# A change to a kernel

A Trainium2 kernel in raw Bass. Each change is traced through the code before it is run; then its result is given, and at the end why.

## The inputs

From the reference program:

~~~python
kernel_name = 'mk_flamingo_gated_d1_seqx_r4_c88f54'
~~~

The reference program's inputs, by name, type and shape:

~~~text
x: float32 [32, 112, 256]
ctx_1024: float32 [32, 375, 256]
g_xattn: float32 [1]
g_ffn: float32 [1]
L0_xattn_Wq: float32 [256, 256]
L0_xattn_bq: float32 [256]
L0_xattn_Wk: float32 [256, 256]
L0_xattn_bk: float32 [256]
L0_xattn_Wv: float32 [256, 256]
L0_xattn_bv: float32 [256]
L0_xattn_Wo: float32 [256, 256]
L0_xattn_bo: float32 [256]
L0_xattn_w1: float32 [64, 3]
L0_xattn_b1: float32 [64]
L0_xattn_w2: float32 [64, 64]
L0_xattn_b2: float32 [64]
L0_xattn_w3: float32 [1, 64]
L0_xattn_b3: float32 [1]
L0_ffn_w_gate: float32 [1024, 256]
L0_ffn_w_up: float32 [1024, 256]
L0_ffn_w_down: float32 [256, 1024]
~~~

## The kernel

This version passes the check below. Parts that the changes do not touch are left out, as marked.

~~~python
import math
from contextlib import ExitStack
import concourse.bass as bass
from concourse import mybir
F32 = mybir.dt.float32
BF16 = mybir.dt.bfloat16
ALU = mybir.AluOpType
ACT = mybir.ActivationFunctionType
AX = mybir.AxisListType
B, SQ, SK, D = 32, 112, 375, 256
H, DK = 16, 16
P = 128
C = D // P
HG = P // DK
KC = 3
KR = P
KEYS = [min(KR, SK - c * KR) for c in range(KC)]
SKP = KC * KR
VW = 32
F = 1024
FC = F // P
DH = 64
LOG_T_MIN, LOG_T_MAX = math.log(0.1), math.log(10.0)
EPS = 1e-5
ROUND = 1.5 * 2.0 ** 23
FLT_MAX = 3.4028234663852886e38
PARTS = 3
K_STACK = [0, 1, 2, 0, 1, 0]
STACK = len(K_STACK) * DK
MROW = STACK
SLOTS = 8
RING = 4
KRING = 6
CRING = 6
VRING = 3
SRING = 8
K_AHEAD = 2
Q_AHEAD = 2
V_LAG = 2
BACK = 26
O_LAG = 4
P_LAG = 5
LN_GROUPS = [(0, 1), (1, 4), (4, 10)]
HOMED = 4
LN2 = math.log(2.0)
TILES = B * SQ // P
GROUP = 2
EARLY_TILES = 22
EARLY_GROUPS = EARLY_TILES // GROUP
HRING, XRING = 3, 6
XSC_MIN = 1e-5 * math.sqrt(EPS)
GROUPS = TILES // GROUP
TAIL = SLOTS * B + 2
def gated_block(nc, x_d, ctx_d, cst, out_d):
    qbounce = nc.dram_tensor("qbounce", (KRING, PARTS, DK * H, SQ), BF16).ap()
    x2_d = nc.dram_tensor("x2_dram", (B, SQ, D), F32).ap()
# ... lines 57 to 59 left out
    with es:
        def sb(name, shape, dt=F32):
            return es.enter_context(nc.sbuf_tensor(name, shape, dt))
        def ps(name, shape, dt=F32):
            return es.enter_context(nc.psum_tensor(name, shape, dt))
        def sem(name):
            return es.enter_context(nc.semaphore(name))
        wq, wk, wv, wo = (sb(f"w{n}_sb", [P, C, D]) for n in "qkvo")
        bq, bk = sb("bq_sb", [P, C]), sb("bk_sb", [P, C])
# ... lines 69 to 72 left out
        gx, tg, ln2 = sb("gx_sb", [P, 1]), sb("tg_sb", [P, 1]), sb("ln2_sb", [P, 1])
        ident, identb = sb("ident_sb", [P, P]), sb("identb_sb", [P, P], BF16)
        hmask = sb("hmask_sb", [P, HG])
        st1, mv = sb("st1", [SQ, B, 6]), sb("mv", [SQ, B, 2])
        rstd, vpe, sdev = sb("rstd", [SQ, B]), sb("vpe", [P, B]), sb("sdev", [P, B])
        ctxt = sb("ctxt", [P, CRING, C, SK])
        xn, xnt = sb("xn", [SQ, D]), sb("xnt", [P, C, SQ])
        kp, qp = sb("kp", [P, 2, C, PARTS, SK], BF16), sb("qp", [P, 2, PARTS, C, SQ], BF16)
        kf, qf = sb("kf", [P, C, SK]), sb("qf", [P, C, SQ])
        room = sb("kst", [P, KRING * H * SKP // 2])
        stacks = room.ap().bitcast(BF16).rearrange("p (i h k) -> p i h k", i=KRING, h=H)
        kst = [stacks[0:MROW + PARTS, i] for i in range(KRING)]
# ... lines 85 to 99 left out
        rl, on, onn, ong = sb("rl", [SQ, H]), sb("on", [SQ, D]), sb("onn", [SQ, D]), sb("ong", [SQ, D])
# ... lines 101 to 103 left out
        LN_REST = LN_GROUPS[-1][1]
        PAIRS = (B - LN_REST) // 2
        x_in_pt = pt[0:SQ, :, :, :].rearrange("s a c q -> s (a c q)")
        passing = [x2[:, :, :], xt[0:SQ, :, :], xm[:, :, :]]
        def x_row(b):
            return x_in_pt[:, b * D:(b + 1) * D]
        FW = D * F // P
        gf, tgf, tgd = sb("gf_sb", [P, 1]), sb("tgf", [P, 1]), sb("tgd", [P, 1])
# ... lines 112 to 127 left out
        def roomy(ring, elements, bf16=False):
            first = room_at[0]
            each = elements // 2 if bf16 else elements
            room_at[0] = first + ring * each
            view = room.ap().bitcast(BF16) if bf16 else room.ap()
            scale = 2 if bf16 else 1
            return [view[:, scale * (first + i * each):scale * (first + (i + 1) * each)] for i in range(ring)]
# ... lines 135 to 137 left out
        def need(k):
            return (P * k + P - 1) // SQ
        def xqt(k):
            slot = k % EARLY_TILES
            home, at = (in_kp, slot) if slot < 17 else (in_kf, slot - 17)
            return home[:, at * D:(at + 1) * D].rearrange("p (c r) -> p c r", c=C)
        p_s = [ps(f"p_s{i}", [P, 2, 512]) for i in range(2)]
        p_t = [ps(f"p_t{i}", [P, 512]) for i in range(2)]
        p_o = ps("p_o", [P, 512])
        p_m = ps("p_m", [P, 512])
        RIDE, RIDE_H, RIDE_G = SK, H // 4 * SQ, H // 4 * SQ + 2 * H
# ... lines 149 to 154 left out
        OT_AT, XT_AT = 2, 0
        V_AT = {6: (0, V_LAG), 7: (1, V_LAG), 0: (2, V_LAG + 1)}
        V_COPY_AT = {7: (0, V_LAG), 0: (1, V_LAG + 1), 1: (2, V_LAG + 1)}
# ... lines 158 to 161 left out
        def st_home(r, i):
            return p_s[1][:, i, :] if r + BACK >= TAIL and r % 2 == 1 else p_t[i][:, :]
        def ride_of(t, m5):
            return last_ride if m5 == B - 1 else ride[t % 2]
        def p_xq(i):
            home = p_s[0].ap().bitcast(BF16).rearrange("p b k -> p (b k)") if i < EARLY_GROUPS else p_t[1].ap().bitcast(BF16)
            return home[:, 0:GROUP * D].rearrange("p (g c r) -> p g c r", g=GROUP, c=C)
        s_wk, s_wq, s_w = sem("s_k_weights"), sem("s_q_weights"), sem("s_weights")
        s_bk, s_k = sem("s_k_bias"), sem("s_ident")
# ... lines 171 to 173 left out
        s_kd = sem("s_k0_split_chain")
# ... lines 175 to 177 left out
        s_ctx = [sem(f"s_ctx{i}") for i in range(CRING)]
        s_pre, s_ln, s_lnq = sem("s_setup_dve"), sem("s_ln_dve"), sem("s_ln_sqrt")
        s_prp, s_pra = sem("s_setup_pool"), sem("s_setup_act")
        s_xn, s_xt, s_xtc = sem("s_xn"), sem("s_xt"), sem("s_xt_copied")
        s_kmm, s_kc, s_kx, s_kp2 = (sem(f"s_k_{i}") for i in ("projected", "copied", "split_chain", "split"))
        s_qmm, s_qc, s_qs, s_qx, s_qp2 = (sem(f"s_q_{i}") for i in ("projected", "copied", "summed", "split_chain", "split"))
        s_vmm, s_vc = sem("s_v_projected"), sem("s_v_copied")
        s_kst = [sem(f"s_kstack{i}") for i in range(KRING)]
# ... lines 186 to 195 left out
        s_gfl, s_abs, s_tot, s_tn, s_scl, s_wqx, s_fw = (sem(f"s_f_{i}") for i in (
            "gate_loaded", "abs_sums", "total", "totals_chain", "scaled", "levels_chain", "levels"))
# ... lines 198 to 206 left out
        WEIGHTS = 11
        PRP_ONES, PRP_ROWS, PRP_LN2, PRP_VA = 1, 3, 4, 4 + VRING
        WQ, IDB, TGBO, W1B = 2, 3, 4, 7
        WRAW_AT, ABS_AT, TOT_AT, VA_AT = (5, -4, 1), (11, 5, 8), 12, 17
        SCALE_AT, LEVELS_AT, SCALED = (16, 13, 14), (19, 14, 16), (3, 1, 2)
        PAIR_AT, PAIR_BN, PAIR_AGGR, ROWS_AT = 2, 6, 7, 9
        TN_TOT, TN_SCALE, TN_TGD = 2, 3, 4
        LN_DONE = 4 * len(LN_GROUPS)
        LN_VPE, LN_ALL = LN_DONE + 1, LN_DONE + 2
        LN_AT, LN_SQRT_AT, LN_RSTD_AT = (None, -15, -7), (None, -15, -7), (None, -15, -7)
        REST_VAR, REST_SQRT, REST_RSTD = PAIR_AT + 3 * PAIRS + 3, PAIR_AT + 3 * PAIRS + 4, PAIR_AT + 3 * PAIRS + 6
        def ln_group(x):
            return next(i for i, (first, end) in enumerate(LN_GROUPS) if first <= x < end)
        def pair_at(t, lag):
            j, off = divmod(t - PAIR_AT - lag, 3)
            return j if off == 0 and 0 <= j < PAIRS else None
        def count(per_batch, n, extra=0):
            return per_batch * n + extra
        def ring_count(per_use, n, ring):
            return per_use * (n // ring + 1)
        ORDER = ["V2", "Q", "K0", "OP", "K1", "OB", "V0", "V1"]
        OF = {"Q": Q_AHEAD, "V0": -V_LAG, "V1": -V_LAG, "V2": -V_LAG - 1, "OP": -P_LAG, "K0": K_AHEAD, "K1": K_AHEAD, "OB": -O_LAG}
        def active(piece, n):
            return 0 <= n + OF[piece] < B
        def emptied(piece, n):
            b = n + OF[piece]
            return {
                "Q": (s_qc, count(1, b, 1)),
                "V0": (s_vc, count(3, b, 1)), "V1": (s_vc, count(3, b, 2)), "V2": (s_vc, count(3, b, 3)),
                "K0": (s_kc, count(2, b, 1)), "K1": (s_kc, count(2, b, 2)),
                "OB": (s_on, count(1, b, 1)), "OP": (s_x2, count(1, b, 1)),
            }[piece]
        def before(piece, n):
            at = ORDER.index(piece)
            while n >= -K_AHEAD:
                at -= 1
                if at < 0:
                    n, at = n - 1, SLOTS - 1
                if n >= -K_AHEAD and active(ORDER[at], n):
                    return emptied(ORDER[at], n)
            return None
        def pair_of(n):
            return n % 2 == 0 and 2 <= n <= B
        BETWEEN = {SLOTS * (B + 3) + 4: 0, SLOTS * (B + 3) + 7: 1, SLOTS * (B + 4) + 2: 2, SLOTS * (B + 4) + 3: 3, SLOTS * (B + 4) + 7: 4, SLOTS * (B + 5) + 6: 5}
        X_AT, SQ_AT = TAIL, 7
        VAR_AT, SQRT_AT, RSTD_AT, RSTD_LATE = SLOTS * B + 6, SLOTS * B + 7, SLOTS * (B + 3) + 2, 18
        LATE_AT = {8: EARLY_GROUPS, 11: EARLY_GROUPS + 1, 14: EARLY_GROUPS + 2}
        def group_at(t, lag):
            i, odd = divmod(t - X_AT - lag, 2)
            return i if odd == 0 and 0 <= i < EARLY_GROUPS else None
        def timeline(slot, tile):
            for t in range(-SLOTS * K_AHEAD, SLOTS * (B + P_LAG + 1) + 7):
                slot(t)
                if t in BETWEEN:
                    tile(BETWEEN[t])
            for s in range(len(BETWEEN), TILES + 6):
                tile(s)
        block = es.enter_context(nc.Block())
        @block.sync
        def _(sp):
            def load_ctx(b):
                sp.dma_start(ctxt[:, b % CRING], ctx_d[b].rearrange("(c p) k -> p c k", p=P)).then_inc(s_ctx[b % CRING], 16)
            def load_xa(b):
                sp.dma_start(xa[:, b % 2, :], x_d[b]).then_inc(s_xa[b % 2], 16)
            def load_w(dst, name, done):
                sp.dma_start(dst[:, :, :], cst[name].rearrange("(c p) o -> p c o", p=P)).then_inc(done, 16)
            def load_x(i):
                first, end = LN_GROUPS[i]
                sp.dma_start(x_in_pt[:, first * D:end * D].rearrange("s (b d) -> s b d", d=D), x_d[first:end].rearrange("b s d -> s b d")).then_inc(s_xs[i], 16)
# ... lines 276 to 281 left out
            load_ctx(2)
            def load_pair(j):
                if j >= len(passing):
                    sp.wait_ge(s_pbn, count(1, j - len(passing), 1))
                b = LN_REST + 2 * j
                sp.dma_start(passing[j % len(passing)], x_d[b:b + 2].rearrange("b s d -> s b d")).then_inc(s_xp[j % len(passing)], 16)
            def stack_k(f, c):
                sp.wait_ge(s_kp2, count(2, f, c + 1))
                for i, part in enumerate(K_STACK):
                    dst = kst[f % KRING][i * DK:(i + 1) * DK].rearrange("d (h c) k -> d h c k", c=C)[:, :, c, 0:SK]
                    sp.dma_start(dst, kp[:, f % 2, c, part, :]).then_inc(s_kst[f % KRING], 16)
            def bounce_q(f):
                sp.wait_ge(s_qp2, count(1, f, 1))
                sp.dma_start(qbounce[f % KRING].rearrange("r (p c) q -> p r (c q)", c=C),
                             qp[:, f % 2].rearrange("p r c q -> p r (c q)")).then_inc(s_qd, 16)
            def load_group(i):
                if i >= 2:
                    sp.wait_ge(s_gx, count(4, i - 2, 1))
                for g in range(GROUP):
                    k = GROUP * i + g
                    sp.dma_start(xl[:, i % 2, g, :], x2_rows[P * k:P * (k + 1)]).then_inc(s_gl[i % 2], 16)
            def slot(t):
# ... lines 304 to 307 left out
                        sp.wait_ge(s_vmm, count(3, n + 3 - CRING, 3))
                    load_ctx(n + 3)
                if p == 3 and 0 <= n - 1 < B:
                    b = n - 1
                    sp.wait_ge(s_mtc, count(1, b, 1))
                    sp.dma_start(qst[b % KRING][MROW:MROW + PARTS], nmt[:, :]).then_inc(s_mrow, 16)
                if p == 4 and 0 <= f < B:
                    bounce_q(f)
                if p == 5 and HOMED <= n + 4 < B:
                    sp.wait_ge(s_xn, count(1, n + 4 - 2, 1))
                    load_xa(n + 4)
                if p == 5 and 0 <= n - 4 < B:
                    m = n - 4
# ... lines 321 to 323 left out
                        sp.wait_ge(s_pbn, PAIRS - 2)
                    sp.dma_start(xm[:, m % 2, :], x_d[m]).then_inc(s_xm[m % 2], 16)
                if p == 5 and 0 <= n - P_LAG < B:
                    m5 = n - P_LAG
                    sp.wait_ge(s_x2, count(1, m5, 1))
                    sp.dma_start(x2_d[m5], x2[:, m5 % 2, :]).then_inc(s_x2d[m5 % 2], 16)
                if p == 6 and 0 <= f < B:
                    if f >= KRING:
                        sp.wait_ge(s_st, count(2 * SLOTS, f - KRING, 2 * SLOTS))
                    stack_k(f, 0)
                if p == 0 and 0 <= n + 1 < B:
                    stack_k(n + 1, 1)
                if p == 7 and 0 <= f < B:
                    sp.wait_ge(s_qd, count(16, f, 16))
                    for row, first in ((0, 0), (3, 1), (5, 2)):
                        src = qbounce[f % KRING][first:PARTS].rearrange("r (d h) q -> (r d) (h q)", d=DK)
                        dst = qst[f % KRING][row * DK:(row + PARTS - first) * DK].rearrange("p h q -> p (h q)")
                        sp.dma_start(dst, src).then_inc(s_qst[f % KRING], 16)
                for i, name in enumerate(("wgt", "wut", "wdt")):
                    if t == WRAW_AT[i]:
                        if i == 0:
                            sp.wait_ge(s_xn, HOMED)
                            sp.wait_ge(s_ln, LN_DONE - 3)
                        sp.dma_start(wraw[i], cst[name].rearrange("(c p) o -> p c o", p=P)).then_inc(s_wl[i], 16)
                j = pair_at(t, 0)
                if j is not None:
                    load_pair(j)
                if 1 <= t - ROWS_AT + 1 < KRING:
                    if t == ROWS_AT:
                        sp.wait_ge(s_prp, PRP_ROWS)
                    sp.dma_start(kst[t - ROWS_AT + 1][MROW:MROW + PARTS], kst[0][MROW:MROW + PARTS]).then_inc(s_ones, 16)
                b = n - P_LAG - 1
                if p == 6 and 0 <= b < B:
# ... lines 357 to 386 left out
        @block.gpsimd
        def _(pool):
            nc.gpsimd.memset(ones, 1.0).then_inc(s_prp, 1)
            pool.wait_ge(s_prp, PRP_ONES)
            nc.gpsimd.memset(stacks[0:MROW + PARTS, :, :, SK:SKP].rearrange("p i h k -> p (i h) k"), 0.0).then_inc(s_prp, 1)
            pool.wait_ge(s_prp, PRP_ONES + 1)
            nc.gpsimd.memset(kst[0][MROW:MROW + PARTS, :, 0:SK], 1.0).then_inc(s_prp, 1)
            pool.wait_ge(s_prp, PRP_ROWS)
            nc.gpsimd.memset(ln2[:, :], LN2).then_inc(s_prp, 1)
            pool.wait_ge(s_prp, PRP_LN2)
            def split_k(b, c):
                pool.wait_ge(s_kc, count(2, b, c + 1))
                if b >= 2:
                    pool.wait_ge(s_kst[(b - 2) % KRING], ring_count(192, b - 2, KRING))
                hi, mid, lo = (kp[:, b % 2, c, i] for i in range(PARTS))
                done = count(6, b, 3 * c) if b == 0 else count(6, b, 3 * c - 3)
                nc.gpsimd.tensor_scalar(hi, kf[:, c], 1.0, 0.0, ALU.mult, ALU.add).then_inc(s_kx, 1)
                pool.wait_ge(s_kx, done + 1)
                nc.gpsimd.tensor_tensor(kf[:, c], kf[:, c], hi, ALU.subtract).then_inc(s_kx, 1)
                pool.wait_ge(s_kx, done + 2)
                nc.gpsimd.tensor_scalar(mid, kf[:, c], 1.0, 0.0, ALU.mult, ALU.add).then_inc(s_kx, 1)
                pool.wait_ge(s_kx, done + 3)
                nc.gpsimd.tensor_tensor(lo, kf[:, c], mid, ALU.subtract).then_inc(s_kp2, 1)
            def split_q(b):
                pool.wait_ge(s_qc, count(1, b, 1))
# ... lines 412 to 417 left out
                pool.wait_ge(s_qs, count(1, b, 1))
                nc.gpsimd.tensor_tensor(qf[:, :, :], qf[:, :, :], hi, ALU.subtract).then_inc(s_qx, 1)
                pool.wait_ge(s_qx, done + 2)
                nc.gpsimd.tensor_scalar(mid, qf[:, :, :], 1.0, 0.0, ALU.mult, ALU.add).then_inc(s_qx, 1)
# ... lines 422 to 424 left out
            def slot(t):
# ... lines 426 to 457 left out
                if p == 2 and pair_of(n):
# ... lines 459 to 461 left out
                    def upto(i):
                        pool.wait_ge(s_fx, 9 * (j - 1) + i)
# ... lines 464 to 468 left out
                    nc.gpsimd.tensor_scalar(fe[:, :], me, even / odd, 0.0, ALU.mult, ALU.add).then_inc(s_fx, 1)
                    nc.gpsimd.tensor_tensor(fb[:, :], me, mo, ALU.subtract).then_inc(s_fx, 1)
                    upto(1)
                    nc.gpsimd.tensor_tensor(fa[:, :], fe[:, :], mo, ALU.add).then_inc(s_fx, 1)
                    upto(3)
                    nc.gpsimd.tensor_scalar(fe[:, :], fb[:, :], even * odd / SK, 0.0, ALU.mult, ALU.add).then_inc(s_fx, 1)
                    nc.gpsimd.tensor_tensor(fc[:, :], ve, vo, ALU.add).then_inc(s_fx, 1)
                    nc.gpsimd.tensor_tensor(prod[:, :, :], sumq[:, t0:t0 + 2, :], sumk[:, t0:t0 + 2, :], ALU.mult).then_inc(s_fx, 1)
# ... lines 477 to 484 left out
                    j = n // 2
                    pool.wait_ge(s_fr, j)
                    nc.gpsimd.tensor_tensor(fd[:, :], fa[:, :], fa[:, :], ALU.mult).then_inc(s_feat, 1)
                    pool.wait_ge(s_feat, 2 * j - 1)
                    pool.wait_ge(s_fx, 9 * j)
                    nc.gpsimd.tensor_tensor(fd[:, :], fd[:, :], fc[:, :], ALU.mult).then_inc(s_feat, 1)
                if p == 5 and 0 < n + 3 < B:
                    x = n + 3
                    pool.wait_ge(s_ln, LN_ALL if x >= LN_REST else 4 * ln_group(x) + 4)
                    pool.wait_ge(s_xt, count(1, x))
                    if x >= HOMED:
                        pool.wait_ge(s_xa[x % 2], ring_count(16, x - HOMED, 2))
                    nc.gpsimd.tensor_scalar(xn[:, :], xa[:, x % 2, :] if x >= HOMED else x_row(x), mv[:, x, 0:1], rstd[:, x:x + 1], ALU.subtract, ALU.mult).then_inc(s_xn, 1)
                if p == 4 and 0 <= n + K_AHEAD < B:
                    split_k(n + K_AHEAD, 0)
# ... lines 500 to 534 left out
        def _(dve):
            steps = [0]
            def chain(ins, done, at):
                steps[0] += 1
                ins.then_inc(done, 1)
                dve.wait_ge(done, at)
            def ln_stats(i):
                first, end = LN_GROUPS[i]
                dve.wait_ge(s_xs[i], 16)
                for b in range(first, end):
                    last = nc.vector.bn_stats(st1[:, b], x_row(b))
                chain(last, s_ln, count(4, i, 1))
                for b in range(first, end):
                    last = nc.vector.bn_aggr(mv[:, b], st1[:, b])
                chain(last, s_ln, count(4, i, 2))
                chain(nc.vector.tensor_scalar(vpe[0:SQ, first:end], mv[:, first:end, 1], EPS, None, ALU.add), s_ln, count(4, i, 3))
            def ln_rstd(i):
                first, end = LN_GROUPS[i]
                dve.wait_ge(s_lnq, i + 1)
                chain(nc.vector.reciprocal(rstd[:, first:end], sdev[0:SQ, first:end]), s_ln, count(4, i, 4))
# ... lines 555 to 559 left out
            chain(nc.vector.tensor_scalar(bq[:, :], bq[:, :], 0.25, None, ALU.mult), s_pre, WQ)
            def split_first_q():
                lo, mid, hi = (qp[:, 0, i] for i in range(PARTS))
                chain(nc.vector.tensor_copy(hi, qf[:, :, :]), s_qx, 1)
                dve.wait_ge(s_qs, 1)
                chain(nc.vector.tensor_tensor(qf[:, :, :], qf[:, :, :], hi, ALU.subtract), s_qx, 2)
                chain(nc.vector.tensor_copy(mid, qf[:, :, :]), s_qx, 3)
                nc.vector.tensor_tensor(lo, qf[:, :, :], mid, ALU.subtract).then_inc(s_qp2, 1)
            def split_first_k():
                hi, mid, lo = (kp[:, 0, 1, i] for i in range(PARTS))
                dve.wait_ge(s_kc, 2)
                chain(nc.vector.tensor_copy(hi, kf[:, 1]), s_kd, 1)
                chain(nc.vector.tensor_tensor(kf[:, 1], kf[:, 1], hi, ALU.subtract), s_kd, 2)
                chain(nc.vector.tensor_copy(mid, kf[:, 1]), s_kd, 3)
                dve.wait_ge(s_kp2, 1)
                nc.vector.tensor_tensor(lo, kf[:, 1], mid, ALU.subtract).then_inc(s_kp2, 1)
            def setup(t):
                for i in range(1, len(LN_GROUPS)):
                    if t == LN_AT[i]:
                        ln_stats(i)
                    if t == LN_RSTD_AT[i]:
                        ln_rstd(i)
                if t == -11:
                    split_first_k()
                if t == -6:
                    dve.wait_ge(s_k, 16)
                    chain(nc.vector.tensor_copy(identb[:, :], ident[:, :]), s_pre, IDB)
                if t == 13:
                    dve.wait_ge(s_w, 16 * WEIGHTS)
# ... lines 589 to 593 left out
                if j is not None:
                    b = LN_REST + 2 * j
                    dve.wait_ge(s_xp[j % len(passing)], ring_count(16, j, len(passing)))
                    for i in range(2):
                        last = nc.vector.bn_stats(st1[:, b + i], passing[j % len(passing)][:, i, :])
# ... lines 599 to 612 left out
            def slot(t):
                n, p = divmod(t, SLOTS)
                m, m5 = n - O_LAG, n - P_LAG
                def copy_v(b, ch):
                    if ch == 0 and b == 0:
                        dve.wait_ge(s_prp, PRP_VA)
                    if ch == 0 and b >= VRING:
                        dve.wait_ge(s_pv, count(4, b - VRING, 4))
                    dve.wait_ge(s_vmm, count(3, b, ch + 1))
                    nc.vector.tensor_tensor(va[b % VRING][0:KEYS[ch], ch, :, 0:DK], p_m[0:KEYS[ch], 0:D].rearrange("k (h d) -> k h d", d=DK),
                                            bv[0:KEYS[ch], :].rearrange("k (h d) -> k h d", d=DK), ALU.add).then_inc(s_vc, 1)
                i = group_at(t, 4)
                if i is not None:
# ... lines 626 to 630 left out
                if p == 2 and 0 <= n + Q_AHEAD < B:
                    b = n + Q_AHEAD
                    dve.wait_ge(s_qmm, count(1, b, 1))
                    if b > 0:
                        dve.wait_ge(s_qp2, count(1, b))
                    nc.vector.tensor_tensor(qf[:, :, :], p_m[:, 0:C * SQ].rearrange("p (c q) -> p c q", c=C),
                                            bq[:, :].unsqueeze(2).to_broadcast([P, C, SQ]), ALU.add).then_inc(s_qc, 1)
                    dve.wait_ge(s_qc, count(1, b, 1))
                    nc.vector.tensor_reduce(sumq[:, b % SRING, :], qf[:, :, :], axis=AX.X, op=ALU.add).then_inc(s_qs, 1)
                    if b == 0:
                        split_first_q()
                if p == 4 and 0 <= m5 < B:
                    dve.wait_ge(s_op, count(1, m5, 1))
                    dve.wait_ge(s_xb, count(1, m5, 1))
                    if m5 >= 2:
                        dve.wait_ge(s_x2d[m5 % 2], ring_count(16, m5 - 2, 2))
                    nc.vector.scalar_tensor_tensor(out=x2[:, m5 % 2, :], in0=p_m[0:SQ, 0:D], scalar=tg[0:SQ, 0:1], in1=xm[:, m5 % 2, :],
                                                   op0=ALU.mult, op1=ALU.add).then_inc(s_x2, 1)
                if p == 6 and 0 <= m < B:
                    ob = p_m[0:SQ, 0:H * VW].rearrange("q (h v) -> q h v", v=VW)
                    dve.wait_ge(s_ob, count(1, m, 1))
                    nc.vector.reciprocal(rl[:, :], ob[:, :, DK]).then_inc(s_rl, 1)
                    dve.wait_ge(s_rl, count(1, m, 1))
                    if m > 0:
                        dve.wait_ge(s_ong, count(1, m))
                    nc.vector.tensor_tensor(on[:, :].rearrange("q (h d) -> q h d", d=DK), ob[:, :, 0:DK],
                                            rl[:, :].unsqueeze(2).to_broadcast([SQ, H, DK]), ALU.mult).then_inc(s_on, 1)
                if p == 4 and pair_of(n):
                    j = n // 2
# ... lines 660 to 714 left out
            def rows_var(first, end, j):
                dve.wait_ge(s_ag, end)
                nc.vector.tensor_scalar(vpe2[:, first:end], mv2[:, first:end, 1], EPS, None, ALU.add).then_inc(s_ln2, 1)
            def rows_scale(first, end, j):
                dve.wait_ge(s_sq2, j + 1)
                nc.vector.reciprocal(rstd2[:, first:end], sdev2[:, first:end]).then_inc(s_ln2, 1)
                dve.wait_ge(s_ln2, count(3, j, 2))
                dve.wait_ge(s_gx, count(4, end // GROUP))
                nc.vector.tensor_tensor(rstd2[:, first:end], rstd2[:, first:end], xsc[:, first:end], ALU.mult).then_inc(s_ln2, 1)
                dve.wait_ge(s_ln2, count(3, j, 3))
                nc.vector.tensor_scalar(gsc[:, first:end], rstd2[:, first:end], wtot[:, 0:1], None, ALU.mult).then_inc(s_gs, 1)
                nc.vector.tensor_scalar(usc[:, first:end], rstd2[:, first:end], wtot[:, 1:2], None, ALU.mult).then_inc(s_gs, 1)
# ... lines 727 to 744 left out
            def quant_group(i):
                dve.wait_ge(s_gr, count(1, i, 1))
                if i == 0:
                    dve.wait_ge(s_qd, 16 * B)
                if i >= 2:
                    dve.wait_ge(s_gt, count(1, i - 2, 1))
                nc.vector.tensor_scalar(fxq[:, i % 2], fxn[:, i % 2], -ROUND, 127.0, ALU.add, ALU.min).then_inc(s_gq, 1)
            def copy_group(i):
                dve.wait_ge(s_gt, count(1, i, 1))
                if i == 0:
                    dve.wait_ge(s_kp2, count(2, B - 1, 2))
                    for b in (B - 2, B - 1):
                        dve.wait_ge(s_kst[b % KRING], ring_count(192, b, KRING))
                for g in range(GROUP):
                    k = GROUP * i + g
                    if k >= EARLY_TILES:
                        dve.wait_ge(s_u, count(1, k - EARLY_TILES, 1))
                    last = nc.vector.tensor_copy(xqt(k), p_xq(i)[:, g])
                last.then_inc(s_gc, 1)
# ... lines 764 to 800 left out
        def _(act):
            def load_w(dst, name, done):
                act.dma_start(dst[:, :, :], cst[name].rearrange("(c p) o -> p c o", p=P)).then_inc(done, 16)
            def load(dst, name, done):
                act.dma_start(dst[:, :], cst[name]).then_inc(done, 16)
            def root(first, end):
                nc.scalar.activation(sdev[0:SQ, first:end], vpe[0:SQ, first:end], ACT.Sqrt).then_inc(s_lnq, 1)
            load_w(wk, "wkt", s_wk)
            load_w(wq, "wqt", s_wq)
            load(bq, "bq", s_wq)
            load(bk, "bk", s_bk)
            act.wait_ge(s_ln, 3)
            root(*LN_GROUPS[0])
            load(gx, "gx", s_gfl)
            load(gf, "gf", s_gfl)
            def slot(t):
                n, p = divmod(t, SLOTS)
                m, f = n - O_LAG, n + K_AHEAD
                for i in range(1, len(LN_GROUPS)):
                    if t == LN_SQRT_AT[i]:
                        act.wait_ge(s_ln, count(4, i, 3))
                        root(*LN_GROUPS[i])
                if t == 0:
                    act.wait_ge(s_gfl, 32)
                    nc.scalar.activation(tg[:, :], gx[:, :], ACT.Tanh).then_inc(s_pra, 1)
                    nc.scalar.activation(tgf[:, :], gf[:, :], ACT.Tanh).then_inc(s_pra, 1)
                if t == -9:
                    for dst, name in ((w2t, "w2t"), (w3b, "w3b"), (b1, "b1"), (b2, "b2"), (b3, "b3"), (hmask, "hmask")):
                        load(dst, name, s_w)
                if t == 1:
                    load_w(wv, "wvt", s_w)
                if t == 2:
                    load(bv, "bv", s_w)
# ... lines 834 to 839 left out
                if p in (3, 5) and 0 <= f < B:
                    c = (p - 3) // 2
                    if f == 0 and c == 0:
                        act.wait_ge(s_bk, 16)
                    act.wait_ge(s_kmm, count(2, f, c + 1))
                    if f > 0:
                        act.wait_ge(s_kp2, count(2, f - 1, c + 1))
                    nc.scalar.activation(kf[:, c], p_m[:, 0:SK], ACT.Identity, bias=bk[:, c:c + 1],
                                         accum_out=sumk[:, f % SRING, c:c + 1]).then_inc(s_kc, 1)
                if p == 7 and pair_of(n):
                    act.wait_ge(s_h2, n // 2)
                    if n > 2:
                        act.wait_ge(s_h3, n // 2 - 1)
                    nc.scalar.activation(hid2[:, :], t_h2, ACT.Gelu, bias=b2[:, 0:1]).then_inc(s_g2, 1)
                if t == REST_SQRT:
                    act.wait_ge(s_ln, LN_VPE)
                    root(LN_REST, B)
                if t == SQRT_AT:
                    act.wait_ge(s_ln2, 1)
                    nc.scalar.activation(sdev2[:, 0:EARLY_TILES], vpe2[:, 0:EARLY_TILES], ACT.Sqrt).then_inc(s_sq2, 1)
                for i in range(3):
# ... lines 861 to 863 left out
                    if t == SCALE_AT[i]:
                        act.wait_ge(s_tn, TN_SCALE)
                        nc.scalar.activation(wraw[i], wraw[i], ACT.Copy, scale=wscale[:, i:i + 1], bias=ROUND).then_inc(s_scl, 1)
                if p == 0 and pair_of(n - 1):
                    act.wait_ge(s_h3, (n - 1) // 2)
# ... lines 869 to 922 left out
            def round_group(i):
                act.wait_ge(s_gx, count(4, i, 4))
                for g in range(GROUP):
                    k = GROUP * i + g
                    last = nc.scalar.activation(fxn[:, i % 2, g], fxn[:, i % 2, g], ACT.Copy, scale=xinv[:, k:k + 1], bias=ROUND)
                last.then_inc(s_gr, 1)
            def tile(s):
# ... lines 930 to 937 left out
                if 0 <= n < TILES:
                    act.wait_ge(s_hinv, count(1, n, 1))
                    if n >= HRING:
                        act.wait_ge(s_hq, count(1, n - HRING, 1))
                    nc.scalar.activation(hr[n % HRING], hh[n % 2], ACT.Copy, scale=hinv[:, n:n + 1], bias=ROUND).then_inc(s_hr, 1)
                n = s - 3
                if 0 <= n < TILES:
# ... lines 945 to 951 left out
                    act.wait_ge(s_ln2, 4)
                    nc.scalar.activation(sdev2[:, EARLY_TILES:TILES], vpe2[:, EARLY_TILES:TILES], ACT.Sqrt).then_inc(s_sq2, 1)
            timeline(slot, tile)
        @block.tensor
        def _(pe):
            pe.wait_ge(s_prp, PRP_ONES)
            for _ in range(14):
                nc.tensor.matmul(p_t[0][:, 0:P], ones, ones, start=True, stop=True)
            def take(piece, n):
                free = before(piece, n)
                if free is not None:
                    pe.wait_ge(*free)
            def slot(t):
                n, p = divmod(t, SLOTS)
                m, m5, f = n - O_LAG, n - P_LAG, n + K_AHEAD
                mm = nc.tensor.matmul
                if t >= 2:
                    pe.wait_ge(s_e1, min(t - 1, SLOTS * B))
                if p == OT_AT and 0 <= m5 < B:
# ... lines 971 to 978 left out
                if p == XT_AT and 0 <= n + Q_AHEAD < B:
# ... lines 980 to 982 left out
                    else:
                        pe.wait_ge(s_xtc, count(1, x))
                    pe.wait_ge(s_xn, count(1, x, 1))
                    for c in range(C):
                        last = nc.tensor.transpose(ride[t % 2][:, c, :], xn[:, c * P:(c + 1) * P], ident[0:SQ, 0:SQ])
                    last.then_inc(s_xt, 1)
                if 0 <= t < SLOTS * B:
                    if p == 0:
                        pe.wait_ge(s_kst[n % KRING], ring_count(192, n, KRING))
                        pe.wait_ge(s_qst[n % KRING], ring_count(48, n, KRING))
                    for i in range(2):
                        h = 2 * p + i
                        last = mm(p_s[t % 2][0:SQ, i, 0:SK], qst[n % KRING][0:STACK, h, :], kst[n % KRING][0:STACK, h, 0:SK], start=True, stop=True)
# ... lines 996 to 1059 left out
                if p == 3 and active("OP", n):
                    take("OP", n)
                    pe.wait_ge(s_otc, count(1, m5, 1))
                    for k in range(C):
                        last = mm(p_m[0:SQ, 0:D], ot[:, k, :], wo[:, k, :], start=(k == 0), stop=(k == C - 1))
                    last.then_inc(s_op, 1)
                if p in (2, 4) and active("K0", n):
                    c = (p - 2) // 2
                    take(f"K{c}", n)
                    if c == 0:
                        if f == 0:
                            pe.wait_ge(s_wk, 16)
                        pe.wait_ge(s_ctx[f % CRING], ring_count(16, f, CRING))
                    for k in range(C):
                        last = mm(p_m[:, 0:SK], wk[:, k, c * P:(c + 1) * P], ctxt[:, f % CRING, k, :], start=(k == 0), stop=(k == C - 1))
                    last.then_inc(s_kmm, 1)
                if p == 5 and active("OB", n):
                    take("OB", n)
# ... lines 1078 to 1085 left out
                if 0 <= r < SLOTS * B:
                    nr, pr = divmod(r, SLOTS)
                    if pr == 0:
                        pe.wait_ge(s_mrow, count(16, nr, 16))
                        if nr == 0:
                            pe.wait_ge(s_prp, PRP_ROWS)
                            pe.wait_ge(s_ones, 16 * (KRING - 1))
                            pe.wait_ge(s_tn, 1)
# ... lines 1094 to 1116 left out
            def transpose_group(i):
                pe.wait_ge(s_gq, count(1, i, 1))
                if i > 0:
                    pe.wait_ge(s_gc, count(1, i))
                for g in range(GROUP):
                    for c in range(C):
                        last = nc.tensor.transpose(p_xq(i)[:, g, c, :], fxq[:, i % 2, g, c * P:(c + 1) * P], identb[:, :])
                last.then_inc(s_gt, 1)
            def product(dst, wm, n):
                for hf in range(2):
                    for k in range(C):
                        last = nc.tensor.matmul(dst[:, hf, :], xqt(n)[:, k, :], wq8[wm][:, k * F + hf * 512:k * F + (hf + 1) * 512],
                                                start=(k == 0), stop=(k == C - 1))
                return last
# ... lines 1131 to 1173 left out
def kernel(x, ctx_1024, g_xattn, g_ffn, L0_xattn_Wq, L0_xattn_bq, L0_xattn_Wk, L0_xattn_bk, L0_xattn_Wv, L0_xattn_bv,
# ... lines 1175 to 1179 left out
    def rows(a, n=P):
        a = np.asarray(a).reshape(-1)
        return np.broadcast_to(a, (n, a.size))
    def by_tile(w):
        w = np.asarray(w)
        return w.reshape(HG, C, DK, -1).transpose(1, 2, 0, 3).reshape(D, -1)
    arrays = {
# ... lines 1187 to 1196 left out
        "ident": np.eye(P, dtype=np.float32), "hmask": np.tile(np.eye(HG, dtype=np.float32), (DK, 1)),
# ... lines 1198 to 1200 left out
    aps = {k[:-5]: nc.dram_tensor(k, a.shape, mybir.dt.from_np(a.dtype), kind="ExternalInput").ap() for k, a in arrays.items()}
    out = nc.dram_tensor("out_dram", (B, SQ, D), F32, kind="ExternalOutput").ap()
# ... lines 1203 to 1205 left out
~~~

## The check

Each version is built for the chip and then run in the instruction-level simulator with its race detector on. The run must end, and the outputs must be finite and agree with the reference within bounds. A version can fail by a data race, a semaphore race, a deadlock, NaN or inf, wrong values, a read of memory that it has not written, or a refusal by the build. The simulator fills memory that was never written with NaN and refuses most reads of bytes that still belong to an earlier tile.

## Change 1, to the kernel above

~~~diff
--- before.py
+++ after.py
@@ -24,6 +24,7 @@
 EPS = 1e-5
 ROUND = 1.5 * 2.0 ** 23
 FLT_MAX = 3.4028234663852886e38
+TWO_ONES = 1.0 + 0x3F80 / 2.0 ** 23
 PARTS = 3
 K_STACK = [0, 1, 2, 0, 1, 0]
 STACK = len(K_STACK) * DK
@@ -213,7 +214,8 @@
         TN_TOT, TN_SCALE, TN_TGD = 2, 3, 4
         LN_DONE = 4 * len(LN_GROUPS)
         LN_VPE, LN_ALL = LN_DONE + 1, LN_DONE + 2
-        LN_AT, LN_SQRT_AT, LN_RSTD_AT = (None, -15, -7), (None, -15, -7), (None, -15, -7)
+        LN_AT, LN_SQRT_AT, LN_RSTD_AT = (None, -16, -6), (None, -13, -4), (None, -16, -4)
+        FIRST_STACK, X2_AT = -10, -8
         REST_VAR, REST_SQRT, REST_RSTD = PAIR_AT + 3 * PAIRS + 3, PAIR_AT + 3 * PAIRS + 4, PAIR_AT + 3 * PAIRS + 6
         def ln_group(x):
             return next(i for i, (first, end) in enumerate(LN_GROUPS) if first <= x < end)
@@ -226,6 +228,9 @@
             return per_use * (n // ring + 1)
         ORDER = ["V2", "Q", "K0", "OP", "K1", "OB", "V0", "V1"]
         OF = {"Q": Q_AHEAD, "V0": -V_LAG, "V1": -V_LAG, "V2": -V_LAG - 1, "OP": -P_LAG, "K0": K_AHEAD, "K1": K_AHEAD, "OB": -O_LAG}
+        FIRST, FIRST_KEYS = 2, {-16: (0, 0), -8: (0, 1), -6: (1, 0), -4: (1, 1)}
+        def k_home(f, c):
+            return p_t[c] if f < FIRST else p_m
         def active(piece, n):
             return 0 <= n + OF[piece] < B
         def emptied(piece, n):
@@ -242,7 +247,7 @@
                 at -= 1
                 if at < 0:
                     n, at = n - 1, SLOTS - 1
-                if n >= -K_AHEAD and active(ORDER[at], n):
+                if n >= -K_AHEAD and active(ORDER[at], n) and not (ORDER[at] in ("K0", "K1") and n + K_AHEAD < FIRST):
                     return emptied(ORDER[at], n)
             return None
         def pair_of(n):
@@ -285,6 +290,14 @@
                     sp.wait_ge(s_pbn, count(1, j - len(passing), 1))
                 b = LN_REST + 2 * j
                 sp.dma_start(passing[j % len(passing)], x_d[b:b + 2].rearrange("b s d -> s b d")).then_inc(s_xp[j % len(passing)], 16)
+            def stack_first():
+                for i, part in sorted(enumerate(K_STACK), key=lambda s: s[1]):
+                    if i == part:
+                        sp.wait_ge(*((s_kx, 1), (s_kx, 3), (s_kp2, 1))[part])
+                    if i == 1:
+                        bounce_q(0)
+                    dst = kst[0][i * DK:(i + 1) * DK].rearrange("d (h c) k -> d h c k", c=C)[:, :, 0, 0:SK]
+                    sp.dma_start(dst, kp[:, 0, 0, part, :]).then_inc(s_kst[0], 16)
             def stack_k(f, c):
                 sp.wait_ge(s_kp2, count(2, f, c + 1))
                 for i, part in enumerate(K_STACK):
@@ -311,7 +324,7 @@
                     b = n - 1
                     sp.wait_ge(s_mtc, count(1, b, 1))
                     sp.dma_start(qst[b % KRING][MROW:MROW + PARTS], nmt[:, :]).then_inc(s_mrow, 16)
-                if p == 4 and 0 <= f < B:
+                if p == 4 and 0 < f < B:
                     bounce_q(f)
                 if p == 5 and HOMED <= n + 4 < B:
                     sp.wait_ge(s_xn, count(1, n + 4 - 2, 1))
@@ -327,11 +340,13 @@
                     m5 = n - P_LAG
                     sp.wait_ge(s_x2, count(1, m5, 1))
                     sp.dma_start(x2_d[m5], x2[:, m5 % 2, :]).then_inc(s_x2d[m5 % 2], 16)
-                if p == 6 and 0 <= f < B:
+                if t == FIRST_STACK:
+                    stack_first()
+                if p == 6 and 0 < f < B:
                     if f >= KRING:
                         sp.wait_ge(s_st, count(2 * SLOTS, f - KRING, 2 * SLOTS))
                     stack_k(f, 0)
-                if p == 0 and 0 <= n + 1 < B:
+                if p == 0 and 0 < n + 1 < B:
                     stack_k(n + 1, 1)
                 if p == 7 and 0 <= f < B:
                     sp.wait_ge(s_qd, count(16, f, 16))
@@ -390,12 +405,14 @@
             pool.wait_ge(s_prp, PRP_ONES)
             nc.gpsimd.memset(stacks[0:MROW + PARTS, :, :, SK:SKP].rearrange("p i h k -> p (i h) k"), 0.0).then_inc(s_prp, 1)
             pool.wait_ge(s_prp, PRP_ONES + 1)
-            nc.gpsimd.memset(kst[0][MROW:MROW + PARTS, :, 0:SK], 1.0).then_inc(s_prp, 1)
+            nc.gpsimd.memset(room[MROW:MROW + PARTS, 0:H * SKP // 2], TWO_ONES).then_inc(s_prp, 1)
             pool.wait_ge(s_prp, PRP_ROWS)
             nc.gpsimd.memset(ln2[:, :], LN2).then_inc(s_prp, 1)
             pool.wait_ge(s_prp, PRP_LN2)
             def split_k(b, c):
                 pool.wait_ge(s_kc, count(2, b, c + 1))
+                if b == 1 and c == 0:
+                    pool.wait_ge(s_kp2, 2)
                 if b >= 2:
                     pool.wait_ge(s_kst[(b - 2) % KRING], ring_count(192, b - 2, KRING))
                 hi, mid, lo = (kp[:, b % 2, c, i] for i in range(PARTS))
@@ -488,7 +505,7 @@
                     pool.wait_ge(s_feat, 2 * j - 1)
                     pool.wait_ge(s_fx, 9 * j)
                     nc.gpsimd.tensor_tensor(fd[:, :], fd[:, :], fc[:, :], ALU.mult).then_inc(s_feat, 1)
-                if p == 5 and 0 < n + 3 < B:
+                if (p == 5 and n >= 0 or t == X2_AT) and 1 < n + 3 < B:
                     x = n + 3
                     pool.wait_ge(s_ln, LN_ALL if x >= LN_REST else 4 * ln_group(x) + 4)
                     pool.wait_ge(s_xt, count(1, x))
@@ -579,7 +596,11 @@
                         ln_stats(i)
                     if t == LN_RSTD_AT[i]:
                         ln_rstd(i)
-                if t == -11:
+                if t == -16:
+                    dve.wait_ge(s_xt, 1)
+                    nc.vector.tensor_scalar(xn[:, :], x_row(1), mv[:, 1, 0:1], rstd[:, 1:2], ALU.subtract, ALU.mult).then_inc(s_xn, 1)
+                if t == -8:
+                    split_first_q()
                     split_first_k()
                 if t == -6:
                     dve.wait_ge(s_k, 16)
@@ -637,8 +658,6 @@
                                             bq[:, :].unsqueeze(2).to_broadcast([P, C, SQ]), ALU.add).then_inc(s_qc, 1)
                     dve.wait_ge(s_qc, count(1, b, 1))
                     nc.vector.tensor_reduce(sumq[:, b % SRING, :], qf[:, :, :], axis=AX.X, op=ALU.add).then_inc(s_qs, 1)
-                    if b == 0:
-                        split_first_q()
                 if p == 4 and 0 <= m5 < B:
                     dve.wait_ge(s_op, count(1, m5, 1))
                     dve.wait_ge(s_xb, count(1, m5, 1))
@@ -805,26 +824,30 @@
                 act.dma_start(dst[:, :], cst[name]).then_inc(done, 16)
             def root(first, end):
                 nc.scalar.activation(sdev[0:SQ, first:end], vpe[0:SQ, first:end], ACT.Sqrt).then_inc(s_lnq, 1)
+            def stack_first():
+                for i, part in sorted(enumerate(K_STACK), key=lambda s: s[1]):
+                    if i == part:
+                        act.wait_ge(*((s_kd, 1), (s_kd, 3), (s_kp2, 2))[part])
+                    dst = kst[0][i * DK:(i + 1) * DK].rearrange("d (h c) k -> d h c k", c=C)[:, :, 1, 0:SK]
+                    act.dma_start(dst, kp[:, 0, 1, part, :]).then_inc(s_kst[0], 16)
             load_w(wk, "wkt", s_wk)
+            load(bk, "bk", s_bk)
             load_w(wq, "wqt", s_wq)
             load(bq, "bq", s_wq)
-            load(bk, "bk", s_bk)
             act.wait_ge(s_ln, 3)
             root(*LN_GROUPS[0])
-            load(gx, "gx", s_gfl)
-            load(gf, "gf", s_gfl)
             def slot(t):
                 n, p = divmod(t, SLOTS)
                 m, f = n - O_LAG, n + K_AHEAD
-                for i in range(1, len(LN_GROUPS)):
-                    if t == LN_SQRT_AT[i]:
-                        act.wait_ge(s_ln, count(4, i, 3))
-                        root(*LN_GROUPS[i])
+                if t == FIRST_STACK:
+                    stack_first()
                 if t == 0:
                     act.wait_ge(s_gfl, 32)
                     nc.scalar.activation(tg[:, :], gx[:, :], ACT.Tanh).then_inc(s_pra, 1)
                     nc.scalar.activation(tgf[:, :], gf[:, :], ACT.Tanh).then_inc(s_pra, 1)
-                if t == -9:
+                if t == -2:
+                    load(gx, "gx", s_gfl)
+                    load(gf, "gf", s_gfl)
                     for dst, name in ((w2t, "w2t"), (w3b, "w3b"), (b1, "b1"), (b2, "b2"), (b3, "b3"), (hmask, "hmask")):
                         load(dst, name, s_w)
                 if t == 1:
@@ -844,8 +867,12 @@
                     act.wait_ge(s_kmm, count(2, f, c + 1))
                     if f > 0:
                         act.wait_ge(s_kp2, count(2, f - 1, c + 1))
-                    nc.scalar.activation(kf[:, c], p_m[:, 0:SK], ACT.Identity, bias=bk[:, c:c + 1],
+                    nc.scalar.activation(kf[:, c], k_home(f, c)[:, 0:SK], ACT.Identity, bias=bk[:, c:c + 1],
                                          accum_out=sumk[:, f % SRING, c:c + 1]).then_inc(s_kc, 1)
+                for i in range(1, len(LN_GROUPS)):
+                    if t == LN_SQRT_AT[i]:
+                        act.wait_ge(s_ln, count(4, i, 3))
+                        root(*LN_GROUPS[i])
                 if p == 7 and pair_of(n):
                     act.wait_ge(s_h2, n // 2)
                     if n > 2:
@@ -955,12 +982,22 @@
         @block.tensor
         def _(pe):
             pe.wait_ge(s_prp, PRP_ONES)
-            for _ in range(14):
+            for _ in range(9):
                 nc.tensor.matmul(p_t[0][:, 0:P], ones, ones, start=True, stop=True)
             def take(piece, n):
                 free = before(piece, n)
                 if free is not None:
                     pe.wait_ge(*free)
+            def first_key(f, c):
+                if f == 0 and c == 0:
+                    pe.wait_ge(s_wk, 16)
+                if c == 0:
+                    pe.wait_ge(s_ctx[f], 16)
+                if f > 0:
+                    pe.wait_ge(s_kc, count(2, f - 1, c + 1))
+                for k in range(C):
+                    last = nc.tensor.matmul(p_t[c][:, 0:SK], wk[:, k, c * P:(c + 1) * P], ctxt[:, f, k, :], start=(k == 0), stop=(k == C - 1))
+                last.then_inc(s_kmm, 1)
             def slot(t):
                 n, p = divmod(t, SLOTS)
                 m, m5, f = n - O_LAG, n - P_LAG, n + K_AHEAD
@@ -986,6 +1023,8 @@
                     for c in range(C):
                         last = nc.tensor.transpose(ride[t % 2][:, c, :], xn[:, c * P:(c + 1) * P], ident[0:SQ, 0:SQ])
                     last.then_inc(s_xt, 1)
+                    if t in FIRST_KEYS:
+                        first_key(*FIRST_KEYS[t])
                 if 0 <= t < SLOTS * B:
                     if p == 0:
                         pe.wait_ge(s_kst[n % KRING], ring_count(192, n, KRING))
@@ -1063,12 +1102,12 @@
                     for k in range(C):
                         last = mm(p_m[0:SQ, 0:D], ot[:, k, :], wo[:, k, :], start=(k == 0), stop=(k == C - 1))
                     last.then_inc(s_op, 1)
-                if p in (2, 4) and active("K0", n):
+                if t in FIRST_KEYS and p != XT_AT:
+                    first_key(*FIRST_KEYS[t])
+                if p in (2, 4) and f >= FIRST and active("K0", n):
                     c = (p - 2) // 2
                     take(f"K{c}", n)
                     if c == 0:
-                        if f == 0:
-                            pe.wait_ge(s_wk, 16)
                         pe.wait_ge(s_ctx[f % CRING], ring_count(16, f, CRING))
                     for k in range(C):
                         last = mm(p_m[:, 0:SK], wk[:, k, c * P:(c + 1) * P], ctxt[:, f % CRING, k, :], start=(k == 0), stop=(k == C - 1))
~~~

### Trace

1. The hunks in order.
- `TWO_ONES`: an fp32 word made of two bf16 values of 1.0.
- `LN_AT`, `LN_SQRT_AT`, `LN_RSTD_AT` are retimed; `FIRST_STACK = -10` and `X2_AT = -8` are new.
- `FIRST_KEYS`, `k_home`: keys of batches 0 and 1 go to `p_t[c]`.
- `before` skips K0/K1 for f < 2.
- SP `stack_first` (`s_kx`, `s_kp2`, `s_kst[0]`, `bounce_q(0)`) replaces `stack_k(0, 0)`, `stack_k(0, 1)` and the p == 4 bounce for f = 0.
- Pool: fp32 memset of `room`; a wait on `s_kp2` ≥ 2; `xn` for x = 2 moves to t = -8, and x = 1 leaves Pool.
- DVE: `xn` for x = 1 at t = -16; `split_first_q` and `split_first_k` at t = -8.
- ACT: `stack_first` for c = 1 at t = -10; loads move; the roots move below the key copy; the key copy reads `k_home`.
- PE: 9 warm-up matmuls; `first_key`; the regular key projection runs only for f ≥ 2.

2. The timeline starts at t = -16 (n = -2, p = 0). The place where DVE's `slot` calls `setup` is left out, so the order inside one DVE slot is not relied on.

3. DVE at t = -16: `ln_stats(1)` takes `s_ln` to 7. `LN_RSTD_AT[1] = -16`, so `ln_rstd(1)` follows with `dve.wait_ge(s_lnq, i + 1)`, a wait for 2. The second root is ACT's at `LN_SQRT_AT[1] = -13`, now placed after the key copy of that slot. What stands before it on ACT?

4. ACT at t = -13 (p = 3, f = 0, c = 0) waits `s_bk` ≥ 16 and `s_kmm` ≥ 1. `s_kmm` reaches 1 from `first_key(0, 0)` on PE at t = -16, inside the `XT_AT` block after the transpose of x = 0. That transpose needs `s_xn` ≥ 1; the writer of `xn` for x = 0 is in lines left out. `first_key(0, 0)` itself waits only on the loads `s_wk` and `s_ctx[0]`. So the copy runs, `s_kc` = 1, `s_ln` ≥ 7 is met, `s_lnq` = 2, and DVE's reciprocal takes `s_ln` to 8. This chain resolves on the printed lines.

5. DVE's new `tensor_scalar` at t = -16 waits `s_xt` ≥ 1, so the transpose of x = 0 has read `xn`. `rstd[:, 1:2]` was written by `ln_rstd(1)`, and `chain` waits for its completion. Both pointer scalars are fp32 in SBUF. `s_xn` = 2.

6. DVE at t = -14 (p = 2, b = 0) copies Q and sums it: `s_qc` = 1, `s_qs` = 1. `split_first_q` no longer follows here.

7. ACT at t = -11: n = -2, p = 5, f = 0, c = 1. The line `act.wait_ge(s_kmm, count(2, f, c + 1))` waits for 2. The second increment comes from `first_key(0, 1)`, listed under key -8. At t = -8, p = 0 = `XT_AT` and x = 1, so the call comes after the transpose of x = 1. That transpose waits `s_xtc` ≥ 1 and `s_xn` ≥ 2. `s_xn` = 2 comes from step 5. The copy that raises `s_xtc` is left out. Does PE wait on ACT between -16 and -8? The waits there belong to the Q projection, whose lines are left out: `before("Q", -2)` finds V2 inactive and returns None. With the copy of x = 0 preceding the Q projection at -15 or -14, PE reaches -8 and `s_kmm` = 2, so `s_kc` = 2.

8. ACT at t = -10 runs `stack_first`. Sorted by part, the pairs are (0,0), (3,0), (5,0), (1,1), (4,1), (2,2). The waits are `s_kd` ≥ 1, `s_kd` ≥ 3 and `s_kp2` ≥ 2, all raised by DVE's `split_first_k` at t = -8. ACT blocks until DVE gets there. DVE at -8 runs `split_first_q`, which needs `s_qs` ≥ 1 (met), then waits `s_kc` ≥ 2 (step 7) and `s_kp2` ≥ 1. Pool's `split_k(0, 0)` at t = -12 needs only `s_kc` ≥ 1, and its done = 0 chain gives `s_kx` 1 to 3 and `s_kp2` = 1. No printed DVE wait before -8 depends on ACT after -10, since `ln_rstd(2)` sits at -4. The cycle does not close.

9. SP's `stack_first`: part 0 follows `s_kx` ≥ 1 (hi written). At i = 1 it waits `s_kx` ≥ 3 (mid written), then `bounce_q(0)` waits `s_qp2` ≥ 1 from DVE at -8. Part 2 follows `s_kp2` ≥ 1, and DVE's increment is ordered after Pool's by `dve.wait_ge(s_kp2, 1)`. Six SP DMAs and six ACT DMAs give 192 on `s_kst[0]`, matching `ring_count(192, 0, KRING)`. At t = -9 SP waits `s_qd` ≥ 16 with only one bounce issued.

10. The Pool memset: `room[96:99, 0:3072]` is H·SKP/2 = 3072 words, exactly `kst[0]` rows 96 to 98. 1.0 + 0x3F80/2^23 has the bits 0x3F803F80. The pad columns 375 to 383 of these rows change from 0 to 1. The pad columns of rows 0 to 95 stay zero, and the stack DMAs write rows 0 to 95, columns 0 to 374, which overlap neither memset. The second-pass matmul that reads rows 96 to 98 is left out; the printed `va` writes are limited to `KEYS[ch]` rows. The earlier zero memset is ordered by `PRP_ONES + 1`.

11. Pool at t = -8 with x = 2 waits `s_ln` ≥ 8 and `s_xt` ≥ 2, so it follows the transpose of x = 1, which followed DVE's write. `s_xn` = 3 arrives in order. At t = -3, n = -1 and the condition is false; x = 3 comes at t = 5. x = 2 is written once.

12. PE at t = -6: `first_key(1, 0)` waits `s_kc` ≥ 1 before it overwrites `p_t[0]`. At -4, `first_key(1, 1)` waits `s_kc` ≥ 2 for `p_t[1]`. ACT at -5 waits `s_kmm` ≥ 3 and `s_kp2` ≥ 1; at -3 it waits `s_kmm` ≥ 4 and `s_kp2` ≥ 2, which protects `kf`. The branch `t in FIRST_KEYS and p != XT_AT` skips -16 and -8, so each key is projected once. The warm-up matmuls in `p_t[0]` precede on PE, and `start=True` overwrites.

13. `p_m` after the skip: `before("Q", -1)` passes K1 and K0 of n = -2 and returns (`s_qc`, 1). `before("Q", 0)` returns (`s_qc`, 2). K0 at n = 0 returns (`s_qc`, 3). Each write follows the last reader. The removed `s_wk` wait is carried by `first_key(0, 0)` earlier on PE. The homes of `ride`, and the first score writes into `p_t`, are left out; PE's wait on `s_kst[1]` at t = 8 follows `s_kc` = 4.

14. Pool's `split_k(1, 0)` at -4 waits `s_kc` ≥ 3 and `s_kp2` ≥ 2, so value 3 cannot stand in for DVE's increment; done = 3 matches `s_kx`. DVE `ln_stats(2)` at -6 gives `s_ln` = 11, ACT's root at -4 gives `s_lnq` = 3, and `ln_rstd(2)` gives 12. The loads of `gx` and `gf` at -2 precede the wait for 32 at t = 0.

15. Every printed wait finds its increment in an order free of cycles, and no printed access lacks an ordering. The riskiest new accesses are the reuse of `p_t[c]` by `first_key(1, c)`, closed by `pe.wait_ge(s_kc, count(2, f - 1, c + 1))`, and ACT's blocking stack, released by DVE at -8. The remaining risk is in left-out ACT and DVE slot lines, where a deadlock or race could hide. The version is expected to pass.

Verdict before the run: it passes the check (chance of passing: 66 in 100).

### Result

The version failed with a data race.

~~~text
RaceCondition: Single-core race (core 0)
WRITE(kst) without proper synchronization with prior op WRITE(kst) which is Pool instruction #6, but this WRITE is only synchronized with Pool instructions through #5. The current op is SDMA packets on HWDGE queue of Activation (qActDynamicHW) engines 0,1,2,3,4,5,6,7,8,9,10,11,12,13,14,15 (#4 on engine 0).
The two writes touch different bytes of one aligned 4-byte SBUF block, which the hardware read-modify-writes as a unit.
Prior Instruction I-1295 :  PL Memset wait:S[s_setup_pool]>=1 out=[dt.bfloat16@kst_set+375:[[36864, 99], [384, 96], [1, 9]]] mode=Const constant=0  update:S[s_setup_pool]++1
Current Instruction I-6630 : ACT DMACopy wait:S[s_k0_split_chain]>=1 out=[dt.bfloat16@kst_set+384:[[36864, 16], [768, 8], [1, 375]]] in=[dt.bfloat16@kp_set+1125:[[4500, 128], [1, 1], [1, 375]]] queue=qActDynamicHW mode=Copy oob_is_err=True cce_op=AluOpType.bypass single_packet=False ant_dge_precooked=False  update:S[s_kstack0]+=16
  F
~~~

## Trying a fix

The message names two unordered writes of `kst`: Pool's pad memset (#6, bf16 elements from 375, step 384, 9 each) and ACT's first c = 1 stack DMA (from 384, step 768, 375 each). The DMA's first run ends at element 758; the next pad starts at 759. Elements 758 and 759 form one 4-byte word, so disjoint bytes still conflict. The change moved this DMA behind `s_kd` ≥ 1; DVE raises it after `s_kc` ≥ 2 and before `dve.wait_ge(s_kp2, 1)`, so nothing carries the memset's completion. The old `stack_k(0, 1)` waited on `s_kp2`. ACT needs `s_prp` ≥ `PRP_ONES + 1` before its first DMA. SP's `stack_first` has the same word at 374/375, but its `s_kx` ≥ 1 follows Pool's setup waits and needs no repair.

~~~diff
--- before.py
+++ after.py
@@ -826,4 +826,5 @@
                 nc.scalar.activation(sdev[0:SQ, first:end], vpe[0:SQ, first:end], ACT.Sqrt).then_inc(s_lnq, 1)
             def stack_first():
+                act.wait_ge(s_prp, PRP_ONES + 1)
                 for i, part in sorted(enumerate(K_STACK), key=lambda s: s[1]):
                     if i == part:
~~~

The wait orders all six ACT stack DMAs after the pad memset. Pool raises `s_prp` to 2 during setup without waiting for ACT, so no cycle arises. The third increment follows Pool's own wait for 2, so it cannot be miscounted. The rows memset touches only partitions 96 to 98, outside these DMAs. The remaining risk is a later fault hidden by this stop, such as a left-out reader of the pads that are now 1.0 or of `p_t`. Chance of passing: 82 in 100.

The patched version passed the check.

The run confirms that the wait removes the reported race and that the check found no further fault; the patched version was not run on a chip. The patch cures the fault: Pool's pad memset completes before any of ACT's stack DMAs is issued. It gives up only ACT's freedom to issue them before that memset. The part 2 DMA was already ordered by `s_kp2` ≥ 2. No other printed place needs mending.

## Why change 1 failed

`SK = 375` is odd, so a 2-byte row's keys end in the middle of a 4-byte word. The rule that an engine's write and an unordered DMA write to one such word conflict comes from the message. Before the change, `sp.wait_ge(s_kp2, count(2, f, c + 1))` held the c = 1 DMAs behind Pool's `split_k(0, 0)`, and so behind all of Pool's printed setup waits.

The Trainium skill ("SBUF — State Buffer") reports that DMAs write exactly the intended bytes at element-aligned addresses. That does not settle the case of a concurrent write to the neighbouring half-word, so harm on a chip is unsettled (not run).

The trace in hindsight. Step 10 went wrong: "the stack DMAs write rows 0 to 95, columns 0 to 374, which overlap neither memset." It compared element ranges and took disjoint elements to need no ordering. The boundary lies at byte 750 of each 768-byte head row, in the middle of a 4-byte word.

Step 8 followed ACT's waits only for deadlock. It never asked whether `(s_kd, 1)` leads back to Pool's memset of the same tensor. No step listed the order that the removed `stack_k(0, 1)` took with it. Step 1 also credited that removal to SP's `stack_first`, though ACT's replaces it.

Step 15's "no printed access lacks an ordering" is false. The counts in steps 9, 12, 13 and 14 hold.

To carry over. When a DMA moves to another queue or to an earlier semaphore, follow the new wait back to every earlier writer whose bytes share an aligned 4-byte word with the DMA's destination, setup memsets included. Compare 2-byte regions by aligned 4-byte word: where rows start on a word, a boundary at an odd column makes unordered neighbouring writes, one by an engine and one by a DMA, conflict for the race detector.
